# A change to a kernel

A Trainium2 kernel in raw Bass for eight cores. Each change is traced through the code before it is run; then its result is given, and at the end why.

## The inputs

From the reference program:

~~~python
kernel_name = 'mk_prb_d1_jaxref_2048_74f4a0'
def setup_inputs(seed: int = 0):
    np.random.seed(seed)
    _w = jnp.asarray
    def _L0_attn_setup():
        import jax, jax.numpy as jnp
        import numpy as np
        EPS = 1.1920929e-07
        def _rms(x):
            return x * jax.lax.rsqrt(jnp.mean(x * x, axis=-1, keepdims=True) + EPS)
        key = jax.random.key(seed)
        k0, k1, k2, k3 = jax.random.split(key, 4)
        B, S, D, DFF = (4, 2048, 2048, 8192)
        x = jax.random.normal(k0, (B, S, D), dtype=jnp.float32)
        w_qkv = jax.random.normal(k1, (3 * D, D), dtype=jnp.float32) * 0.02
        w_swiglu = jax.random.normal(k2, (2 * DFF, D), dtype=jnp.float32) * 0.02
        w_out = jax.random.normal(k3, (D, DFF), dtype=jnp.float32) * 0.02
        return {'x': x, 'w_qkv': w_qkv, 'w_swiglu': w_swiglu, 'w_out': w_out}
    _L0_attn_in = _L0_attn_setup()
    def _L0_ffn_setup():
        import jax, jax.numpy as jnp
        import numpy as np
        HIDDEN = 2048
        INTER = 8192
        SCALE = 64.0
        def fwht(x):
            orig_shape = x.shape
            n = orig_shape[-1]
            x = x.reshape(-1, n)
            h = 1
            while h < n:
                x = x.reshape(-1, n // (2 * h), 2, h)
                a, b = (x[:, :, 0, :], x[:, :, 1, :])
                x = jnp.stack([a + b, a - b], axis=2).reshape(-1, n)
                h *= 2
            return (x / jnp.sqrt(jnp.asarray(n, x.dtype))).reshape(orig_shape)
        key = jax.random.key(seed)
        ks = jax.random.split(key, 8)
        inp = jax.random.normal(ks[0], (4, 2048, HIDDEN), dtype=jnp.float32)
        SU_ug = jnp.where(jax.random.bernoulli(ks[1], 0.5, (HIDDEN,)), 1.0, -1.0).astype(jnp.float32)
        SU_dp = jnp.where(jax.random.bernoulli(ks[2], 0.5, (INTER,)), 1.0, -1.0).astype(jnp.float32)
        Wscale_ug = jax.random.uniform(ks[3], (2 * INTER,), jnp.float32, 0.5, 1.5)
        Wscale_dp = jax.random.uniform(ks[4], (HIDDEN,), jnp.float32, 0.5, 1.5)
        W_up = jax.random.normal(ks[5], (INTER, HIDDEN), dtype=jnp.float32) * 0.02
        W_gate = jax.random.normal(ks[6], (INTER, HIDDEN), dtype=jnp.float32) * 0.02
        W_down = jax.random.normal(ks[7], (HIDDEN, INTER), dtype=jnp.float32) * 0.02
        return {'input': inp, 'SU_ug': SU_ug, 'SU_dp': SU_dp, 'Wscale_ug': Wscale_ug, 'Wscale_dp': Wscale_dp, 'W_up': W_up, 'W_gate': W_gate, 'W_down': W_down}
    _L0_ffn_in = _L0_ffn_setup()
    _d = {
        "L0_attn_x": _L0_attn_in["x"],
        "L0_attn_w_qkv": _L0_attn_in["w_qkv"],
        "L0_attn_w_swiglu": _L0_attn_in["w_swiglu"],
        "L0_attn_w_out": _L0_attn_in["w_out"],
        "L0_ffn_SU_ug": _L0_ffn_in["SU_ug"],
        "L0_ffn_SU_dp": _L0_ffn_in["SU_dp"],
        "L0_ffn_Wscale_ug": _L0_ffn_in["Wscale_ug"],
        "L0_ffn_Wscale_dp": _L0_ffn_in["Wscale_dp"],
        "L0_ffn_W_up": _L0_ffn_in["W_up"],
        "L0_ffn_W_gate": _L0_ffn_in["W_gate"],
        "L0_ffn_W_down": _L0_ffn_in["W_down"],
    }
    _x0 = _d["L0_attn_x"]
    _d["L0_attn_x"] = jax.random.normal(jax.random.fold_in(jax.random.key(seed), 1), (2, 8192, 2048), dtype=_x0.dtype)
    del _x0
    return _d
~~~

## The kernel

This version passes the check below. Parts that the changes do not touch are left out, as marked.

~~~python
import numpy as np
import ml_dtypes
import concourse.bass as bass
import concourse.mybir as mybir
from contextlib import ExitStack
from concourse.bass_utils import run_bass_kernel_spmd
F32 = mybir.dt.float32
BF16 = mybir.dt.bfloat16
AF = mybir.ActivationFunctionType
ALU = mybir.AluOpType
D = 2048
T = 2048
NT = 4
TTK = 512
KCH = 16
NB = 48
NO = 16
# ... lines 18 to 27 left out
class Prog:
    def __init__(self, nc, es):
# ... lines 30 to 42 left out
        self.wdT = ap("wdT", [128, 128, 1024], F32, kind=inp)
# ... lines 44 to 52 left out
        self.xq_sp = ap("xq_sp", [NT, 128, KCH, TTK], BF16, kind=mid)
# ... lines 54 to 56 left out
        self.res_sp = ap("res_sp", [16, 128, T], F32, kind=mid)
        self.proj_sp = ap("proj_sp", [16, 128, T], F32, kind=mid)
        self.wdm_sp = ap("wdm_sp", [16, 128, 64 * 128], F32, kind=mid)
# ... lines 60 to 64 left out
        self.cmsk = sb("cmsk", [128, 4], F32)
# ... lines 66 to 73 left out
        self.bank = [es.enter_context(nc.psum_tensor(f"bank{i}", [128, TTK], F32)) for i in range(8)]
    def place(self, name, off, shape, dt):
        return self.nc.alloc_sbuf_tensor_at(name, shape, dt, offset=self.base + int(off))
    def at(self, name, kb, shape, dt):
        return self.place(name, (128 + kb) * KB, shape, dt)
    def sem(self, name):
        return self.es.enter_context(self.nc.semaphore(name))
    def sems(self, name, n):
        return [self.sem(f"{name}{i}") for i in range(n)]
    def w0(self, kc, c0, n):
        a = c0 // 512 * 8192 + kc * 512 + c0 % 512
        return self.big[:, a:a + n]
# ... lines 86 to 91 stand in the diff
        s = g.sem
        self.c_in = g.sems("f_c_in", 8)
        self.on_dv = s("f_on_dv")
        self.c_dv = s("f_c_dv")
        self.w_in = g.sems("f_w_in", 8)
        self.fm_in, self.tm_in = g.sems("f_fm_in", 5), g.sems("f_tm_in", 2)
# ... lines 98 to 103 stand in the diff
        self.os_dv, self.os_ac, self.ov_dv = s("o_os_dv"), s("o_os_ac"), s("o_ov_dv")
        self.odg_dv, self.ob_pe, self.ob_ac, self.os_st = s("o_dg_dv"), s("o_b_pe"), s("o_b_ac"), s("o_s_st")
        self.oxq_dv, self.oxq_st = s("o_xq_dv"), s("o_xq_st")
        self.rx_in, self.rx_dv, self.rx_st = g.sems("o_rx_in", 2), s("o_rx_dv"), g.sems("o_rx_st", 2)
        at = g.at
        self.xt = [at(f"f_xt{i}", 4 * i, [128, D], BF16) for i in range(2)]
        self.bco = at("f_bco", 8, [128, 512], F32)
        self.ot = [at(f"f_ot{i}", 10 + 2 * i, [128, TTK], F32) for i in range(2)]
        self.odg = at("f_odg", 10, [128, 640], F32)
        self.eye = at("f_eye", 14, [128, 128], F32)
        self.dg = at("f_dg", 14.5, [128, 128], F32)
        self.ones = at("f_ones", 15, [128, 128], F32)
        self.s0 = at("f_s0", 15.5, [128, 128], F32)
        self.acc_w = at("f_acc_w", 16, [128, D], F32)
        self.acc_kv = at("f_acc_kv", 24, [128, D], F32)
        self.xc = [at(f"f_xc{i}", 32 + 4 * i, [128, D], BF16) for i in range(5)]
        self.w = [at(f"f_w{i}", 52 + 4 * i, [128, D], BF16) for i in range(3)]
        self.wv = [at(f"f_wv{i}", 64 + 2 * i, [128, TTK], F32) for i in range(2)]
        self.rx = [at(f"f_rx{i}", 68 + 2 * i, [128, TTK], F32) for i in range(2)]
        self.junk = at("f_junk", 72, [128, TTK], BF16)
        self.smt = at("f_smt", 73, [128, 64], F32)
        self.bn = at("f_bn", 73.25, [128, 48], F32)
        self.os = at("f_os", 73.5, [128, 16], F32)
        self.xo = at("f_xo", 74, [128, D], BF16)
        self.tu = at("f_tu", 74, [128, 64], F32)
        self.tg = at("f_tg", 74.25, [128, 64], F32)
        self.td = at("f_td", 74.5, [128, 16], F32)
# ... lines 131 to 152 stand in the diff
                q.wait_ge(self.st_dv, 4 * (b - 1))
            q.dma_start(out=self.xt[b % 2][:, :], in_=g.xf_tm[b]).then_inc(self.tm_in[b % 2], 16)
        def weight(i):
            half, c = divmod(i, 4)
            q.dma_start(out=g.big[:, 8192 * i:8192 * i + 8192], in_=g.wqkvT[1 + half, c]
                        ).then_inc(self.w_in[i], 16)
        tm(0)
        fm(0)
# ... lines 161 to 185 stand in the diff
    def sync(self, s):
        g = self.g
        def rx_load(o, i):
            n = 4 * o + i
            if n >= 2:
                s.wait_ge(self.rx_st[n % 2], 16 * (n // 2))
            s.dma_start(out=self.rx[n % 2][:, :], in_=g.xo_fm[o][:, 512 * i:512 * i + 512]
                        ).then_inc(self.rx_in[n % 2], 16)
        s.dma_start(out=self.eye[:, :], in_=g.eye[:, :]).then_inc(self.c_in[7], 16)
        s.dma_start(out=g.h128sb[:, :], in_=g.h128in[:, :]).then_inc(self.c_in[0], 16)
        s.dma_start(out=g.cmsk[:, :], in_=g.cmask[:, :]).then_inc(self.c_in[1], 16)
        s.dma_start(out=self.sudp[:, :], in_=g.su_dp2[:, :]).then_inc(self.c_in[2], 16)
        s.dma_start(out=g.suug[:, :], in_=g.su_ug2[:, :]).then_inc(self.c_in[3], 16)
# ... lines 199 to 275 stand in the diff
            s.wait_ge(self.st_dv, 4 * b + 3)
            s.activation(self.sm(b, 4), self.sm(b, 2), AF.Ln).then_inc(self.sm_ac, 1)
            s.wait_ge(self.sm_ac, 2 * b + 1)
            s.activation(self.sm(b, 5), self.sm(b, 4), AF.Exp, scale=-0.5).then_inc(self.sm_ac, 1)
        def own_scale(o):
            a = 5 * o
            s.wait_ge(self.os_dv, 4 * (o + 1))
            s.activation(self.os[:, 4:5], self.os[:, 2:3], AF.Ln).then_inc(self.os_ac, 1)
            s.activation(self.os[:, 5:6], self.os[:, 3:4], AF.Ln).then_inc(self.os_ac, 1)
            s.wait_ge(self.os_ac, a + 2)
# ... lines 286 to 310 stand in the diff
            s.activation(self.sm(b, 11), self.sm(b, 10), AF.Ln, scale=1.0 / D,
                         bias=self.sm(b, 3)).then_inc(self.sg_ac, 1)
# ... lines 313 to 327 stand in the diff
                    s.wait_ge(self.rx_dv, 8 * o)
                s.copy(self.bco[:, :], self.ps_b[:, :]).then_inc(self.ob_ac, 1)
# ... lines 330 to 332 left out
                s.copy(self.s0[:, :], self.ps_b[:, 0:128]).then_inc(self.ob_ac, 1)
    def vector(self, v):
        g = self.g
        def stats(b):
            v.wait_ge(self.tm_in[b % 2], 16 * (b // 2 + 1))
            for c in range(4):
                m = v.bn_stats(self.bn[:, 6 * c:6 * c + 6], self.xt[b % 2][:, 512 * c:512 * c + 512])
            m.then_inc(self.st_dv, 1)
            v.wait_ge(self.st_dv, 4 * b + 1)
            v.bn_aggr(self.sm(b, 0, 2), self.bn[:, 0:24]).then_inc(self.st_dv, 1)
            v.wait_ge(self.st_dv, 4 * b + 2)
            v.tensor_scalar(self.sm(b, 2), self.sm(b, 1), 1.0 + EPS_RMS, EPS_RMS * EPS_LN,
                            ALU.mult, ALU.add).then_inc(self.st_dv, 1)
            v.wait_ge(self.st_dv, 4 * b + 3)
            v.tensor_single_scalar(self.sm(b, 3), self.sm(b, 2), EPS_RMS, ALU.mult
                                   ).then_inc(self.st_dv, 1)
            if b >= 1:
                v.wait_ge(self.mb_pe, b)
            v.tensor_scalar_mul(self.dg[:, :], self.eye[:, :], self.sm(b, 0)).then_inc(self.dg_dv, 1)
        def centre(b):
# ... lines 353 to 359 stand in the diff
            for c in range(4):
                m = v.bn_stats(self.bn[:, 24 + 6 * c:30 + 6 * c], self.xo[:, 512 * c:512 * c + 512])
            m.then_inc(self.os_dv, 1)
            v.wait_ge(self.os_dv, 4 * o + 1)
            v.bn_aggr(self.os[:, 0:2], self.bn[:, 24:48]).then_inc(self.os_dv, 1)
            v.wait_ge(self.os_dv, 4 * o + 2)
            v.tensor_scalar(self.os[:, 2:3], self.os[:, 1:2], 1.0 + EPS_RMS, EPS_RMS * EPS_LN,
                            ALU.mult, ALU.add).then_inc(self.os_dv, 1)
            v.tensor_single_scalar(self.os[:, 3:4], self.os[:, 1:2], EPS_LN, ALU.add
                                   ).then_inc(self.os_dv, 1)
        def own_rows(o):
            v.wait_ge(self.os_ac, 5 * (o + 1))
            v.tensor_mul(self.os[:, 7:8], self.os[:, 0:1], self.os[:, 6:7]).then_inc(self.ov_dv, 1)
            v.tensor_single_scalar(self.os[:, 8:9], self.os[:, 11:12], 1.0, ALU.add
                                   ).then_inc(self.ov_dv, 1)
            v.tensor_mul(self.os[:, 9:10], self.os[:, 0:1], self.os[:, 11:12]).then_inc(self.ov_dv, 1)
# ... lines 376 to 378 left out
            for r in range(5):
                v.tensor_scalar_mul(self.odg[:, 128 * r:128 * r + 128], self.eye[:, :],
                                    self.os[:, 6 + r:7 + r]).then_inc(self.odg_dv, 1)
        def bcast(r):
            return self.bco[:, 128 * r:128 * r + 128].unsqueeze(1).to_broadcast([128, 4, 128])
        def own_xq(o):
            v.wait_ge(self.ofm_in, 16 * (o + 1))
            v.wait_ge(self.ob_ac, 2 * (o + 1))
            for i in range(4):
# ... lines 388 to 390 left out
                v.tensor_mul(t, x, bcast(0)).then_inc(self.oxq_dv, 1)
                v.wait_ge(self.oxq_dv, 2 * n + 1)
                v.tensor_sub(x, t, bcast(1)).then_inc(self.oxq_dv, 1)
        def own_res(o, i):
            n = 4 * o + i
            v.wait_ge(self.rx_in[n % 2], 16 * (n // 2 + 1))
            x = self.rx[n % 2][:, :].rearrange("p (k t) -> p k t", k=4)
            v.tensor_mul(x, x, bcast(2)).then_inc(self.rx_dv, 1)
            v.wait_ge(self.rx_dv, 2 * n + 1)
            v.tensor_sub(x, x, bcast(3)).then_inc(self.rx_dv, 1)
        def consts():
            v.memset(g.onesm[:, :], 1.0)
            v.memset(g.onesf[:, :], 1.0)
            v.memset(g.eps[:, 0:1], EPS_RMS)
            v.memset(g.eps[:, 1:2], 1e-6)
            v.wait_ge(self.c_in[4], 16)
            v.tensor_single_scalar(g.combu[:, :], self.tu[:, :], 64.0, ALU.mult).then_inc(self.c_dv, 1)
            v.wait_ge(self.c_in[2], 16)
            v.wait_ge(self.c_dv, 1)
            v.tensor_mul(g.combu[:, :], g.combu[:, :], self.sudp[:, :]).then_inc(self.c_dv, 1)
            v.wait_ge(self.c_in[5], 16)
            v.tensor_single_scalar(g.combg[:, :], self.tg[:, :], 64.0, ALU.mult).then_inc(self.c_dv, 1)
            v.wait_ge(self.c_in[6], 16)
# ... lines 414 to 423 stand in the diff
                                   ).then_inc(self.v_dv, 1)
            v.wait_ge(self.v_dv, n + 1)
            acc = self.acc_kv[:, 512 * c:512 * c + 512]
            if b == 0:
                v.tensor_copy(acc, self.wv[n % 2][:, :]).then_inc(self.a_dv, 1)
            else:
                v.tensor_add(acc, acc, self.wv[n % 2][:, :]).then_inc(self.a_dv, 1)
        def weights(b):
# ... lines 432 to 437 stand in the diff
        v.wait_ge(self.c_in[7], 16)
# ... lines 439 to 448 stand in the diff
                centre(b + 1)
            if first is not None:
# ... lines 451 to 465 stand in the diff
    return 32 * t + 16 + j
def gq(t, j):
# ... lines 468 to 470 left out
class Own:
    def __init__(self, g, f):
        self.g, self.f = g, f
        s = g.sem
        self.xq_in = g.sems("w_xq_in", 4)
        self.wq_in = g.sems("w_wq_in", 4)
        self.c_pe, self.cp_ac, self.sq_ac = s("w_c_pe"), s("w_cp_ac"), s("w_sq_ac")
# ... lines 478 to 481 left out
        self.r_st, self.r_in = g.sems("w_r_st", 2), s("w_r_in")
        self.z_dv, self.z_ac, self.y_dv, self.y_st = s("w_z_dv"), s("w_z_ac"), s("w_y_dv"), g.sems("w_y_st", 2)
        at = g.at
        self.slot = [at(f"w_slot{i}", 16 * i, [128, KCH * TTK], BF16) for i in range(2)]
        self.kb = at("w_kb", 32, [128, KCH * TTK], BF16)
# ... lines 487 to 498 left out
        self.ps_v = [g.bank[4], g.bank[5], g.bank[2]]
# ... lines 500 to 514 left out
    def sync(self, s):
        g, f = self.g, self.f
        def tile(t, dst, sem):
            s.dma_start(out=dst[:, :], in_=g.xq_sp[t].rearrange("p k t -> p (k t)")).then_inc(sem, 16)
# ... lines 519 to 522 left out
        s.wait_ge(f.oxq_st, 16 * NO)
        s.wait_ge(f.rx_st[0], 16 * 2 * NO)
        s.wait_ge(f.rx_st[1], 16 * 2 * NO)
        s.wait_ge(f.st_dv, 4 * NB)
        s.wait_ge(f.cen_dv, NB)
# ... lines 528 to 558 left out
    def tensor(self, pe):
        g, f = self.g, self.f
        def sums(n):
            j = n % KCH
            pe.wait_ge(self.sq_ac, n + 1)
# ... lines 564 to 567 left out
        def carries():
            pe.wait_ge(f.aw_dv, NB)
            pe.wait_ge(f.a_dv, 4 * NB)
# ... lines 571 to 574 left out
        def normed(n, w, x, bank):
            if n >= 3:
                pe.wait_ge(self.cp_ac, n - 2)
                pe.wait_ge(self.sq_ac, n - 2)
# ... lines 579 to 581 left out
        for t in range(NT):
            pe.wait_ge(self.xq_in[t % 2], 16 * (t // 2 + 1))
            for j in range(KCH):
                n = 16 * t + j
                if n == 0:
                    pe.wait_ge(f.e_ac, 4 * NB)
# ... lines 588 to 624 left out
    def sigma(self, s, i):
# ... lines 626 to 628 left out
        s.activation(self.sig[:, :], self.ps_s[:, :], AF.Ln, scale=1.0 / D,
                     bias=self.g.eps[:, 0:1]).then_inc(self.sg_ac, 1)
# ... lines 631 to 635 left out
    def scalar(self, s):
# ... lines 637 to 643 left out
        def ratio(t, j):
# ... lines 645 to 649 left out
            s.activation(self.wc[n % 2][:, :], self.wc[n % 2][:, :], AF.Ln,
                         bias=self.g.eps[:, 1:2]).then_inc(self.rc_ac, 1)
# ... lines 652 to 654 left out
        def weight(t, j):
            n = 16 * t + j
            s.wait_ge(self.ks_dv, n + 1)
            s.activation(self.sl(self.kb, j), self.tmp[n % 2][:, :], AF.Exp).then_inc(self.x_ac, 1)
        for t in range(NT):
            for j in range(KCH):
# ... lines 661 to 663 left out
                else:
                    s.wait_ge(f.v_pe, 4 * NB)
# ... lines 666 to 714 left out
    def vector(self, v):
        g = self.g
        def scaled(t, j):
# ... lines 718 to 723 left out
            v.tensor_mul(self.tmp[n % 2][:, :], self.sl(self.kb, j), self.sig[:, :]).then_inc(self.ks_dv, 1)
        def value(t, j):
            n = 16 * t + j
            v.wait_ge(self.x_ac, n + 1)
            v.wait_ge(self.c_pe, gv(t, j) + 1)
            if n >= 8:
                v.wait_ge(self.sc_dv, 2 * (n - 7))
            v.tensor_mul(self.sl(self.wvr, n % 8), self.ps_v[n % 3][:, :], self.sl(self.kb, j)
                         ).then_inc(self.wv_dv, 1)
# ... lines 733 to 768 left out
        for t in range(1, NT):
            for j in range(8):
                self.query(v, t - 1, 2 * j)
                self.query(v, t - 1, 2 * j + 1)
                self.result(v, t - 1, 2 * j)
# ... lines 774 to 780 stand in the diff
def unit_done(n):
    m = n - WO
    if not 0 <= m < 3 * NPIECE or m % 3 == 0:
        return None
    return 2 * (m // 3) + m % 3 - 1
def xh_at(n, late):
    m = n - XO - late
    return m // 3 if m % 3 == 0 and 0 <= m < 3 * NXH else None
def slot_of(n):
    r, m = divmod(n, 192)
# ... lines 791 to 793 left out
class Ffn:
    def __init__(self, g, own):
# ... lines 796 to 798 left out
        self.w_in = g.sems("ff_w_in", RING)
        self.f_pe = s("ff_f_pe")
        self.sg_ac, self.mid_dv = s("ff_sg_ac"), s("ff_mid_dv")
# ... lines 802 to 815 stand in the diff
        self.ps_o = [g.bank[0], g.bank[1]]
        self.ps_h = [g.bank[3], g.bank[6]]
    def mid(self, k, t):
        return self.g.big[:, k * 1024 + t * TTK:k * 1024 + (t + 1) * TTK]
    def actt(self, k, t):
        return self.own.slot[1 - t][:, k * TTK:(k + 1) * TTK]
    @staticmethod
    def nmid(st, p, t):
        return 128 * (st // 2) + 2 * p + t
    @staticmethod
    def nout(st, oc, t):
        return 32 * (st // 2) + 2 * oc + t
    def gpsimd(self, q):
        g, own = self.g, self.own
        q.wait_ge(own.r_dv, 64)
        for n in range(NSLOT):
            st, h, i = slot_of(n)
            if n >= RING:
                q.wait_ge(self.f_pe, 2 * (n - RING + 1))
            if st in (0, 2):
                src = g.wswT[i]
            elif st in (4, 6):
                src = g.wugT[i]
            elif st in (1, 3):
# ... lines 840 to 846 stand in the diff
        g, own = self.g, self.own
        def act_load(src, h):
            for t in range(2):
                s.dma_start(out=own.slot[1 - t][:, :], in_=src[2 * h + t]).then_inc(self.act_in, 16)
        def base_load(m):
# ... lines 852 to 855 left out
            src = g.res_sp if st < 4 else g.proj_sp
            s.dma_start(out=self.ob[t][:, :], in_=src[oc][:, tt * TTK:(tt + 1) * TTK]).then_inc(self.b_in[t], 16)
        def store(m):
            st, oc, t = 2 * (m // 32) + 1, (m % 32) // 2, m % 2
            tt = 2 * (m // 32 % 2) + t
            s.wait_ge(self.ob_dv, m + 1)
# ... lines 862 to 871 stand in the diff
                s.wait_ge(self.xh_pe, 2 * x)
            s.dma_start(out=self.wb[0][:, :].rearrange("p (k t) -> p k t", k=KCH),
                        in_=g.xq_sp[tt][:, :, 64 * pc:64 * pc + 64]).then_inc(self.xh_in, 16)
            if x >= 2:
                s.wait_ge(self.xh_dv, 11 * (x - 2) + 3)
# ... lines 877 to 879 left out
        for n in range(NSLOT):
# ... lines 881 to 888 left out
            if x is not None and x + 1 < NXH:
                xh_load(x + 1)
            x = xh_at(n, 3)
            if x is not None:
                s.wait_ge(self.xh_dv, 11 * (x + 1))
# ... lines 894 to 902 stand in the diff
                    if st == 1:
                        act_load(g.y_sp, 1)
                    else:
                        s.wait_ge(self.xh_st, 16 * NXH)
# ... lines 907 to 909 left out
            if st % 2 == 1 and i % 4 == 3:
                oc = i // 4
                for t in range(2):
                    store(self.nout(st, oc, t))
# ... lines 914 to 938 stand in the diff
        g, own = self.g, self.own
        for n in range(NSLOT):
            st, h, i = slot_of(n)
            w = self.ring[n % RING]
            if i == 0 and st % 2 == 0 and st > 0:
                pe.wait_ge(self.act_in, 32 * (st // 2))
            pe.wait_ge(self.w_in[n % RING], 16 * (n // RING + 1))
            wk = lambda kc: w[:, kc * 128:(kc + 1) * 128]
# ... lines 947 to 973 left out
            if x is not None:
                pe.wait_ge(self.xh_dv, 11 * x + 1)
                if x == 0:
                    pe.wait_ge(own.sg_ac, 16)
                for c in range(2):
                    pe.matmul(self.ps_h[c][:, :], g.h128sb[:, :], self.wb[0][:, c * TTK:(c + 1) * TTK],
                              start=True, stop=True).then_inc(self.xh_pe, 1)
            u = unit_done(n - 1) if n >= 1 else None
            if u is not None and u >= NPIECE:
                k = u - NPIECE
                pe.wait_ge(self.wd_dv, 6 * (u + 1))
                if k >= 1:
                    pe.wait_ge(self.wd_ac, 2 * k)
                for c in range(2):
                    pe.matmul(self.ps_h[c][:, :], g.h128sb[:, :], self.wb[k % 2][:, c * TTK:(c + 1) * TTK],
# ... lines 989 to 994 stand in the diff
                own.sigma(s, 7)
            if st % 2 == 0 and i % 2 == 1:
                p = i // 2
                for t in range(2):
# ... lines 999 to 1004 left out
                    else:
                        s.activation(self.sg[t][:, :], self.ps_g[t][:, :], AF.Silu,
                                     scale=g.combg[:, p:p + 1]).then_inc(self.sg_ac, 1)
            if 1 <= n < 17:
                own.act_sigmoid(s, 48 + n - 1)
# ... lines 1010 to 1021 stand in the diff
            u, r = divmod(o, 6)
            s, d = divmod(r, 2)
            first = self.wx[2 * (u % 2)]
            other = self.wx[2 * (u % 2) + 1] if u < NPIECE else self.wx[1]
            src = other if s == 1 else first
            dst = first if s == 1 else other
            if s == 2 and u >= NPIECE:
                dst = self.wb[u % 2]
                if u < NPIECE + 2:
                    v.wait_ge(self.wm_st[1], 16 * 64)
                else:
                    v.wait_ge(self.wd_pe, 2 * (u - NPIECE - 1))
            if r == 0 and 2 <= u <= NPIECE + 1:
                v.wait_ge(self.wm_st[u % 2 if u < NPIECE else 0], 16 * (min(u, NPIECE) // 2))
            width = 128 * 2 ** s
            i3 = src[:, :].rearrange("p (b two w) -> p b two w", two=2, w=width)
            o3 = dst[:, :].rearrange("p (b two w) -> p b two w", two=2, w=width)
            if o == 0:
                v.wait_ge(self.xh_dv, 11 * NXH)
            if r == 0:
                v.wait_ge(self.wd_in[u % 2], 16 * (u // 2 + 1))
            if o >= 1:
                v.wait_ge(self.wd_dv, o - d)
            if d == 0:
                v.tensor_add(o3[:, :, 0, :], i3[:, :, 0, :], i3[:, :, 1, :]).then_inc(self.wd_dv, 1)
            else:
                v.tensor_sub(o3[:, :, 1, :], i3[:, :, 0, :], i3[:, :, 1, :]).then_inc(self.wd_dv, 1)
        def xh_scale(x):
            v.wait_ge(self.xh_in, 32 * (x + 1))
            w = self.wb[0][:, :].rearrange("p (k t) -> p k t", k=KCH)
            v.tensor_mul(w, w, g.suug[:, :].unsqueeze(2).to_broadcast([128, KCH, 64])
                         ).then_inc(self.xh_dv, 1)
        def xh_leave(x, c):
            v.wait_ge(self.xh_pe, 2 * x + c + 1)
            s0 = self.s0[:, 64 * (x % 2):64 * (x % 2) + 64].unsqueeze(1).to_broadcast([128, 8, 64])
            v.tensor_mul(self.wx[0][:, c * TTK:(c + 1) * TTK].rearrange("p (k t) -> p k t", k=8),
                         self.ps_h[c][:, :].rearrange("p (k t) -> p k t", k=8), s0
                         ).then_inc(self.xh_dv, 1)
        def xh_stage(x, r):
            src = self.wx[r % 2]
            dst = self.wb[1] if r == 3 else self.wx[1 - r % 2]
            if r == 3 and x >= 1:
                v.wait_ge(self.xh_st, 16 * x)
            i3 = src[:, :].rearrange("p (b two w) -> p b two w", two=2, w=64 * 2 ** r)
            o3 = dst[:, :].rearrange("p (b two w) -> p b two w", two=2, w=64 * 2 ** r)
            v.wait_ge(self.xh_dv, 11 * x + 3 + 2 * r)
            v.tensor_add(o3[:, :, 0, :], i3[:, :, 0, :], i3[:, :, 1, :]).then_inc(self.xh_dv, 1)
            v.tensor_sub(o3[:, :, 1, :], i3[:, :, 0, :], i3[:, :, 1, :]).then_inc(self.xh_dv, 1)
# ... lines 1070 to 1153 left out
def _tile_w(wT):
    K, O = wT.shape
    kc, oc = K // 128, O // 128
    t = wT.reshape(kc, 128, oc, 128).transpose(2, 1, 0, 3)
    return np.ascontiguousarray(t)
def _prep_inputs(L0_attn_x, L0_attn_w_qkv, L0_attn_w_swiglu, L0_attn_w_out,
# ... lines 1160 to 1177 left out
    wdT = f(np.asarray(L0_ffn_W_down, np.float32).reshape(16, 128, 8, 8, 128)
# ... lines 1179 to 1197 left out
        m.update(xf_fm=xf_fm, xf_tm=xf_tm, xo_fm=f(xfm[b, NO * l:NO * l + NO]),
                 xo_tm=f(xtm[b, NO * l:NO * l + NO]), cmask=cm)
# ... lines 1200 to 1210 left out
~~~

## The check

Each version is built for the chip and then run in the instruction-level simulator with its race detector on. The run must end, and the outputs must be finite and agree with the reference within bounds. A version can fail by a data race, a semaphore race, a deadlock, NaN or inf, wrong values, a read of memory that it has not written, or a refusal by the build. The simulator fills memory that was never written with NaN and refuses most reads of bytes that still belong to an earlier tile.

## Change 1, to the kernel above

~~~diff
--- before.py
+++ after.py
@@ -86,6 +86,7 @@
     def w1(self, kc, c0, n):
         a = 32768 + c0 // 512 * 8192 + kc * 512 + c0 % 512
         return self.big[:, a:a + n]
+LEAD = 3
 class Foreign:
     def __init__(self, g):
         self.g = g
@@ -98,6 +99,7 @@
         self.st_dv, self.sm_ac = s("f_st_dv"), s("f_sm_ac")
         self.dg_dv, self.mb_pe = s("f_dg_dv"), s("f_mb_pe")
         self.cen_dv = s("f_cen_dv")
+        self.kr_ac = s("f_kr_ac")
         self.k_pe, self.sq_ac, self.sg_ac, self.e_ac = s("f_k_pe"), s("f_sq_ac"), s("f_sg_ac"), s("f_e_ac")
         self.v_pe, self.v_dv, self.a_dv, self.aw_dv = s("f_v_pe"), s("f_v_dv"), s("f_a_dv"), s("f_aw_dv")
         self.otm_in, self.ofm_in = s("o_tm_in"), s("o_fm_in")
@@ -131,22 +133,20 @@
         self.sudp = at("f_sudp", 74.75, [128, 64], F32)
         self.ps_k = g.bank[0:4]
         self.ps_v = g.bank[4:6]
-        self.ps_m = g.bank[6][:, 0:128]
-        self.ps_b = g.bank[7]
+        self.ps_m = [g.bank[6 + i][:, 0:128] for i in range(2)]
+        self.ps_b = g.bank[6]
     def sm(self, b, k, n=1):
         c = 16 * (b % 4) + k
         return self.smt[:, c:c + n]
     @staticmethod
-    def own_first(b):
-        return (b - 3) // 2 if b >= 3 and b % 2 == 1 and (b - 3) // 2 < NO else None
-    @staticmethod
-    def own_second(b):
-        return (b - 4) // 2 if b >= 4 and b % 2 == 0 and (b - 4) // 2 < NO else None
+    def own_at(b, step):
+        o, r = divmod(b - 5 - step, 2)
+        return o if r == 0 and 0 <= o < NO else None
     def gpsimd(self, q):
         g = self.g
         def fm(b):
             if b >= 5:
-                q.wait_ge(self.v_pe, 4 * (b - 4))
+                q.wait_ge(self.v_pe, 4 * max(b - 4, LEAD))
             q.dma_start(out=self.xc[b % 5][:, :], in_=g.xf_fm[b]).then_inc(self.fm_in[b % 5], 16)
         def tm(b):
             if b >= 2:
@@ -161,25 +161,34 @@
         weight(0)
         tm(1)
         fm(1)
-        for i in range(1, 4):
-            weight(i)
-        for i in range(4, 8):
-            weight(i)
-            if i == 4:
-                fm(2)
-                tm(2)
-        for b in range(NB):
+        tm(2)
+        fm(2)
+        weight(1)
+        weight(2)
+        weight(3)
+        tm(3)
+        fm(3)
+        weight(4)
+        weight(5)
+        tm(4)
+        fm(4)
+        weight(6)
+        weight(7)
+        for b in range(5, 7):
+            tm(b)
+            fm(b)
+        for b in range(LEAD + 1, NB):
             if b + 3 < NB:
                 fm(b + 3)
                 tm(b + 3)
-            o = self.own_first(b + 1)
+            o = self.own_at(b + 1, 0)
             if o is not None:
                 if o == 0:
                     q.wait_ge(self.c_dv, 4)
                 else:
                     q.wait_ge(self.oxq_st, 16 * o)
                 q.dma_start(out=self.xo[:, :], in_=g.xo_tm[o]).then_inc(self.otm_in, 16)
-            o = self.own_first(b)
+            o = self.own_at(b, 0)
             if o is not None:
                 q.wait_ge(self.os_dv, 4 * o + 1)
                 q.dma_start(out=self.xo[:, :], in_=g.xo_fm[o]).then_inc(self.ofm_in, 16)
@@ -199,77 +208,105 @@
         s.dma_start(out=self.tu[:, :], in_=g.wscu2[:, :]).then_inc(self.c_in[4], 16)
         s.dma_start(out=self.tg[:, :], in_=g.wscg2[:, :]).then_inc(self.c_in[5], 16)
         s.dma_start(out=self.td[:, :], in_=g.wscdp2[:, :]).then_inc(self.c_in[6], 16)
-        for b in range(NB):
-            o = self.own_first(b)
+        def rx_store(o, i):
+            n = 4 * o + i
+            s.wait_ge(self.rx_dv, 2 * (n + 1))
+            s.dma_start(out=g.res_sp[4 * i:4 * i + 4, :, 128 * o:128 * o + 128].rearrange(
+                "c p t -> p c t"),
+                in_=self.rx[n % 2][:, :].rearrange("p (c t) -> p c t", c=4)
+                ).then_inc(self.rx_st[n % 2], 16)
+        rx_load(0, 0)
+        rx_load(0, 1)
+        for b in range(LEAD + 1, NB):
+            o, x, r = (self.own_at(b, i) for i in range(3))
+            if x is not None:
+                s.wait_ge(self.oxq_dv, 8 * (x + 1))
+                s.dma_start(out=g.xq_sp[x // 4][:, :, 128 * (x % 4):128 * (x % 4) + 128],
+                            in_=self.xo[:, :].rearrange("p (k t) -> p k t", k=KCH)
+                            ).then_inc(self.oxq_st, 16)
+                for i in range(2):
+                    rx_store(x, i)
+                    rx_load(x, i + 2)
+            if r is not None:
+                for i in range(2, 4):
+                    rx_store(r, i)
+                    if r + 1 < NO:
+                        rx_load(r + 1, i - 2)
             if o is not None:
-                rx_load(o, 0)
-                rx_load(o, 1)
                 s.wait_ge(self.ob_ac, 2 * (o + 1))
                 s.dma_start(out=g.s0_sp[o], in_=self.s0[:, :]).then_inc(self.os_st, 16)
-            o = self.own_second(b)
-            if o is not None:
-                s.wait_ge(self.oxq_dv, 8 * (o + 1))
-                s.dma_start(out=g.xq_sp[o // 4][:, :, 128 * (o % 4):128 * (o % 4) + 128],
-                            in_=self.xo[:, :].rearrange("p (k t) -> p k t", k=KCH)
-                            ).then_inc(self.oxq_st, 16)
-                for i in range(4):
-                    n = 4 * o + i
-                    s.wait_ge(self.rx_dv, 2 * (n + 1))
-                    s.dma_start(out=g.res_sp[4 * i:4 * i + 4, :, 128 * o:128 * o + 128].rearrange(
-                        "c p t -> p c t"),
-                        in_=self.rx[n % 2][:, :].rearrange("p (c t) -> p c t", c=4)
-                        ).then_inc(self.rx_st[n % 2], 16)
-                    if i < 2:
-                        rx_load(o, i + 2)
     def tensor(self, pe):
         g = self.g
-        def keys(b):
-            pe.wait_ge(self.cen_dv, b + 1)
-            for c in range(4):
-                if b == 0:
-                    pe.wait_ge(self.w_in[c], 16)
-                else:
-                    pe.wait_ge(self.e_ac, 4 * (b - 1) + c + 1)
-                for kc in range(KCH):
-                    m = pe.matmul(self.ps_k[c][:, :], self.xc[b % 5][:, 128 * kc:128 * kc + 128],
-                                  g.w0(kc, 512 * c, 512), start=(kc == 0), stop=(kc == KCH - 1))
-                m.then_inc(self.k_pe, 1)
+        def keys(b, c, bank):
+            for kc in range(KCH):
+                m = pe.matmul(bank[:, :], self.xc[b % 5][:, 128 * kc:128 * kc + 128],
+                              g.w0(kc, 512 * c, 512), start=(kc == 0), stop=(kc == KCH - 1))
+            m.then_inc(self.k_pe, 1)
+        def values(b, c, n):
+            if n >= 2:
+                pe.wait_ge(self.v_dv, n - 1)
+            for kc in range(KCH):
+                m = pe.matmul(self.ps_v[n % 2][:, :], self.xc[b % 5][:, 128 * kc:128 * kc + 128],
+                              g.w1(kc, 512 * c, 512), start=(kc == 0), stop=(kc == KCH - 1))
+            m.then_inc(self.v_pe, 1)
         def spread(b):
             pe.wait_ge(self.dg_dv, b + 1)
-            if b >= 1:
-                pe.wait_ge(self.cen_dv, b)
-            pe.matmul(self.ps_m, self.ones[:, :], self.dg[:, :], start=True, stop=True
+            if b >= 2:
+                pe.wait_ge(self.cen_dv, b - 1)
+            o = self.own_at(b - 3, 0)
+            if o is not None:
+                pe.wait_ge(self.ob_ac, 2 * (o + 1))
+            pe.matmul(self.ps_m[b % 2], self.ones[:, :], self.dg[:, :], start=True, stop=True
                       ).then_inc(self.mb_pe, 1)
         def own_spread(o, i):
             pe.wait_ge(self.odg_dv, 5 * (o + 1))
+            pe.wait_ge(self.cen_dv, 2 * o + 7)
             if o or i:
                 pe.wait_ge(self.ob_ac, 2 * o + i)
             w = 128 if i else 512
             pe.matmul(self.ps_b[:, 0:w], self.ones[:, :], self.odg[:, 512 * i:512 * i + w],
                       start=True, stop=True).then_inc(self.ob_pe, 1)
-        def values(b, o):
-            for c in range(4):
-                n = 4 * b + c
-                if o is not None and c >= 2:
-                    own_spread(o, c - 2)
-                if b == 0:
-                    pe.wait_ge(self.w_in[4 + c], 16)
-                if n >= 2:
-                    pe.wait_ge(self.v_dv, n - 1)
-                for kc in range(KCH):
-                    m = pe.matmul(self.ps_v[n % 2][:, :], self.xc[b % 5][:, 128 * kc:128 * kc + 128],
-                                  g.w1(kc, 512 * c, 512), start=(kc == 0), stop=(kc == KCH - 1))
-                m.then_inc(self.v_pe, 1)
         pe.wait_ge(self.on_dv, 1)
         spread(0)
         spread(1)
-        for b in range(NB):
-            keys(b)
-            if b + 2 < NB:
-                spread(b + 2)
-            if b >= 1:
-                values(b - 1, self.own_first(b))
-        values(NB - 1, None)
+        for c in range(4):
+            pe.wait_ge(self.w_in[c], 16)
+            for b in range(LEAD):
+                n = LEAD * c + b
+                if c == 0:
+                    pe.wait_ge(self.cen_dv, b + 1)
+                if n >= 4:
+                    pe.wait_ge(self.kr_ac, n - 3)
+                keys(b, c, self.ps_k[n % 4])
+                if c == 0 and b == 0:
+                    spread(2)
+            if c == 2:
+                spread(3)
+        pe.wait_ge(self.cen_dv, LEAD + 1)
+        for c in range(4):
+            pe.wait_ge(self.w_in[4 + c], 16)
+            for b in range(LEAD):
+                values(b, c, LEAD * c + b)
+            if c == 0:
+                pe.wait_ge(self.kr_ac, 4 * LEAD)
+            keys(LEAD, c, self.ps_k[c])
+            if c == 2:
+                spread(4)
+        for b in range(LEAD + 1, NB + 1):
+            if b < NB:
+                pe.wait_ge(self.cen_dv, b + 1)
+                for c in range(4):
+                    pe.wait_ge(self.e_ac, 4 * (b - 1) + c + 1)
+                    keys(b, c, self.ps_k[c])
+                if b == LEAD + 1:
+                    spread(5)
+                if b + 2 < NB:
+                    spread(b + 2)
+            o = self.own_at(b, 0)
+            for c in range(4):
+                if o is not None and c >= 2:
+                    own_spread(o, c - 2)
+                values(b - 1, c, 4 * (b - 1) + c)
     def scalar(self, s):
         g = self.g
         def scale(b):
@@ -286,25 +323,13 @@
             s.activation(self.os[:, 6:7], self.os[:, 4:5], AF.Exp, scale=-0.5).then_inc(self.os_ac, 1)
             s.activation(self.os[:, 11:12], self.os[:, 5:6], AF.Exp, scale=-0.5).then_inc(self.os_ac, 1)
             s.activation(self.os[:, 12:13], self.os[:, 4:5], AF.Exp, scale=0.5).then_inc(self.os_ac, 1)
-        def square(b, c):
-            s.wait_ge(self.k_pe, 4 * b + c + 1)
-            if b or c:
-                s.wait_ge(self.sq_ac, 4 * b + c)
-            s.activation(self.junk[:, :], self.ps_k[c][:, :], AF.Square,
+        def square(b, c, n, bank):
+            s.wait_ge(self.k_pe, n + 1)
+            if n:
+                s.wait_ge(self.sq_ac, n)
+            s.activation(self.junk[:, :], bank[:, :], AF.Square,
                          accum_out=self.sm(b, 6 + c)).then_inc(self.sq_ac, 1)
-        scale(0)
-        scale(1)
-        for b in range(NB):
-            square(b, 0)
-            square(b, 1)
-            if b + 2 < NB:
-                scale(b + 2)
-            square(b, 2)
-            o = self.own_first(b)
-            if o is not None:
-                own_scale(o)
-            square(b, 3)
-            s.wait_ge(self.sq_ac, 4 * (b + 1))
+        def factor(b):
             s.activation(self.junk[:, 0:4], self.sm(b, 6, 4), AF.Copy,
                          accum_out=self.sm(b, 10)).then_inc(self.sg_ac, 1)
             s.wait_ge(self.sg_ac, 3 * b + 1)
@@ -313,15 +338,44 @@
             s.wait_ge(self.sg_ac, 3 * b + 2)
             s.activation(self.sm(b, 12), self.sm(b, 11), AF.Exp, scale=-0.5).then_inc(self.sg_ac, 1)
             s.wait_ge(self.sg_ac, 3 * b + 3)
-            if b == 0:
-                s.wait_ge(self.c_in[1], 16)
-            if b >= 3:
-                s.wait_ge(self.v_dv, 4 * (b - 2))
-                s.wait_ge(self.aw_dv, b - 2)
+        def weight(b, c, src):
+            s.activation(self.w[b % 3][:, 512 * c:512 * c + 512], src, AF.Exp,
+                         scale=self.sm(b, 12), bias=g.cmsk[:, b // 16:b // 16 + 1]).then_inc(self.e_ac, 1)
+        for b in range(LEAD):
+            scale(b)
+        for c in range(4):
+            for b in range(LEAD):
+                n = LEAD * c + b
+                square(b, c, n, self.ps_k[n % 4])
+                s.copy(self.w[b][:, 512 * c:512 * c + 512], self.ps_k[n % 4][:, :]).then_inc(self.kr_ac, 1)
+        s.wait_ge(self.c_in[1], 16)
+        s.wait_ge(self.sq_ac, 4 * LEAD)
+        s.wait_ge(self.kr_ac, 4 * LEAD)
+        for b in range(LEAD):
+            factor(b)
             for c in range(4):
-                s.activation(self.w[b % 3][:, 512 * c:512 * c + 512], self.ps_k[c][:, :], AF.Exp,
-                             scale=self.sm(b, 12), bias=g.cmsk[:, b // 16:b // 16 + 1]
-                             ).then_inc(self.e_ac, 1)
+                weight(b, c, self.w[b][:, 512 * c:512 * c + 512])
+        scale(LEAD)
+        for b in range(LEAD, NB):
+            square(b, 0, 4 * b, self.ps_k[0])
+            square(b, 1, 4 * b + 1, self.ps_k[1])
+            if b == LEAD:
+                scale(4)
+            elif b == LEAD + 1:
+                scale(5)
+            if b > LEAD and b + 2 < NB:
+                scale(b + 2)
+            square(b, 2, 4 * b + 2, self.ps_k[2])
+            o = self.own_at(b, 0)
+            if o is not None:
+                own_scale(o)
+            square(b, 3, 4 * b + 3, self.ps_k[3])
+            s.wait_ge(self.sq_ac, 4 * (b + 1))
+            factor(b)
+            s.wait_ge(self.v_dv, 4 * max(b - 2, LEAD))
+            s.wait_ge(self.aw_dv, b - 2)
+            for c in range(4):
+                weight(b, c, self.ps_k[c][:, :])
             if o is not None:
                 s.wait_ge(self.ob_pe, 2 * o + 1)
                 if o >= 1:
@@ -353,7 +407,7 @@
             v.wait_ge(self.mb_pe, b + 1)
             v.wait_ge(self.fm_in[b % 5], 16 * (b // 5 + 1))
             x = self.xc[b % 5][:, :].rearrange("p (k t) -> p k t", k=KCH)
-            v.tensor_sub(x, x, self.ps_m.unsqueeze(1).to_broadcast([128, KCH, 128])
+            v.tensor_sub(x, x, self.ps_m[b % 2].unsqueeze(1).to_broadcast([128, KCH, 128])
                          ).then_inc(self.cen_dv, 1)
         def own_stats(o):
             v.wait_ge(self.otm_in, 16 * (o + 1))
@@ -414,10 +468,8 @@
             v.tensor_single_scalar(g.combdp[:, :], self.td[:, :], 64.0, ALU.mult).then_inc(self.c_dv, 1)
             v.wait_ge(self.c_in[0], 16)
             v.wait_ge(self.c_in[3], 16)
-        def value(b, c):
-            n = 4 * b + c
+        def value(b, c, n):
             v.wait_ge(self.v_pe, n + 1)
-            v.wait_ge(self.e_ac, n + 1)
             v.wait_ge(self.sm_ac, 2 * (b + 1))
             v.scalar_tensor_tensor(self.wv[n % 2][:, :], self.ps_v[n % 2][:, :], self.sm(b, 5),
                                    self.w[b % 3][:, 512 * c:512 * c + 512], ALU.mult, ALU.mult
@@ -432,6 +484,7 @@
             if b == 0:
                 v.tensor_copy(self.acc_w[:, :], self.w[0][:, :]).then_inc(self.aw_dv, 1)
             else:
+                v.wait_ge(self.aw_dv, b)
                 v.tensor_add(self.acc_w[:, :], self.acc_w[:, :], self.w[b % 3][:, :]
                              ).then_inc(self.aw_dv, 1)
         v.memset(self.ones[:, :], 1.0).then_inc(self.on_dv, 1)
@@ -439,10 +492,28 @@
         stats(0)
         stats(1)
         centre(0)
-        for b in range(NB + 1):
+        stats(2)
+        centre(1)
+        centre(2)
+        consts()
+        stats(3)
+        centre(3)
+        v.wait_ge(self.e_ac, 4 * LEAD)
+        for b in range(LEAD):
+            weights(b)
+        for c in range(4):
+            for b in range(LEAD):
+                value(b, c, LEAD * c + b)
+            if c == 1:
+                stats(4)
+            if c == 2:
+                centre(4)
+        for b in range(LEAD + 1, NB + 1):
+            if b == LEAD + 1:
+                stats(5)
             if b + 2 < NB:
                 stats(b + 2)
-            first, second = self.own_first(b), self.own_second(b)
+            first, second, third = (self.own_at(b, i) for i in range(3))
             if first is not None:
                 own_stats(first)
             if b + 1 < NB:
@@ -451,15 +522,14 @@
                 own_rows(first)
             if second is not None:
                 own_xq(second)
-            if b == 0:
-                consts()
-            if b >= 1:
-                v.wait_ge(self.e_ac, 4 * b)
-                weights(b - 1)
-                for c in range(4):
-                    value(b - 1, c)
-                    if second is not None:
-                        own_res(second, c)
+            v.wait_ge(self.e_ac, 4 * b)
+            weights(b - 1)
+            for c in range(4):
+                value(b - 1, c, 4 * (b - 1) + c)
+                if second is not None and c % 2 == 1:
+                    own_res(second, c // 2)
+                if third is not None and c < 2:
+                    own_res(third, 2 + c)
 def gk(t, j):
     return 32 * t + j
 def gv(t, j):
@@ -774,7 +844,7 @@
                 self.result(v, t - 1, 2 * j + 1)
 NSLOT = 768
 NPIECE = 128
-RING = 5
+RING = 4
 NXH = 32
 XO = 18
 WO = XO + 3 * NXH + 3
@@ -802,14 +872,14 @@
         self.b_in, self.ob_dv, self.ob_st = g.sems("ff_b_in", 2), s("ff_ob_dv"), g.sems("ff_ob_st", 2)
         self.xh_in, self.xh_dv, self.xh_pe, self.xh_st = s("xh_in"), s("xh_dv"), s("xh_pe"), s("xh_st")
         self.wm_st, self.wd_in, self.wd_dv = g.sems("ff_wm_st", 2), g.sems("ff_wd_in", 2), s("ff_wd_dv")
-        self.wd_pe, self.wd_ac, self.wd_st = s("ff_wd_pe"), s("ff_wd_ac"), s("ff_wd_st")
+        self.wd_pe, self.wd_ac, self.wd_st = s("ff_wd_pe"), s("ff_wd_ac"), g.sems("ff_wd_st", 2)
         at = g.at
-        self.ring = [at(f"ff_ring{i}", kb, [128, 2048], BF16) for i, kb in enumerate((52, 56, 60, 64, 48))]
+        self.ring = [at(f"ff_ring{i}", kb, [128, 2048], BF16) for i, kb in enumerate((52, 56, 60, 64))]
         self.sg = [at(f"ff_sg{i}", 32 + 2 * i, [128, TTK], F32) for i in range(2)]
         self.ob = [at(f"ff_ob{i}", 36 + 2 * i, [128, TTK], F32) for i in range(2)]
         self.wx = [at(f"ff_wx{i}", kb, [128, 1024], F32) for i, kb in enumerate((40, 44, 68, 72))]
         self.wb = [at(f"ff_wb{i}", 72 + 2 * i, [128, 1024], BF16) for i in range(2)]
-        self.we = at("ff_we", 76, [128, 1024], BF16)
+        self.we = [at(f"ff_we{i}", kb, [128, 1024], BF16) for i, kb in enumerate((76, 48))]
         self.s0 = at("ff_s0", 76, [128, 128], F32)
         self.ps_u = [g.bank[4], g.bank[5]]
         self.ps_g = [g.bank[2], g.bank[7]]
@@ -840,7 +910,8 @@
                 src = g.woutT[i // 4][:, 16 * (i % 4):16 * (i % 4) + 16, :]
             else:
                 if st == 5 and i % 4 == 0:
-                    q.wait_ge(self.wd_st, 16 * 8 * (i // 4 + 1))
+                    for k in range(2):
+                        q.wait_ge(self.wd_st[k], 16 * 4 * (i // 4 + 1))
                 src = g.wdh_sp[i // 4][:, 2048 * (i % 4):2048 * (i % 4) + 2048]
             q.dma_start(out=self.ring[n % RING][:, :], in_=src).then_inc(self.w_in[n % RING], 16)
     def sync(self, s):
@@ -862,10 +933,6 @@
             dst = g.proj_sp[oc][:, tt * TTK:(tt + 1) * TTK] if st < 4 else g.out_fm[oc * 128:(oc + 1) * 128,
                                                            tt * TTK:(tt + 1) * TTK]
             s.dma_start(out=dst, in_=self.ob[t][:, :]).then_inc(self.ob_st[t], 16)
-        def unit_load(u):
-            src = g.wdT[u] if u < NPIECE else g.wdm_sp[(u - NPIECE) // 8][
-                :, 1024 * (u % 8):1024 * (u % 8) + 1024]
-            s.dma_start(out=self.wx[2 * (u % 2)][:, :], in_=src).then_inc(self.wd_in[u % 2], 16)
         def xh_load(x):
             tt, pc = divmod(x, 8)
             if x >= 1:
@@ -894,9 +961,6 @@
                 s.dma_start(out=g.xh_sp[x // 8][:, :, 64 * (x % 8):64 * (x % 8) + 64],
                             in_=self.wb[1][:, :].rearrange("p (k t) -> p k t", k=KCH)
                             ).then_inc(self.xh_st, 16)
-                if x == NXH - 1:
-                    unit_load(0)
-                    unit_load(1)
             if st % 2 == 1 and i == 0:
                 if st < 7:
                     s.wait_ge(self.f_pe, 2 * n)
@@ -914,25 +978,12 @@
                 if oc < 15:
                     for t in range(2):
                         base_load(self.nout(st, oc + 1, t))
-            u = unit_done(n)
-            if u is not None:
-                s.wait_ge(self.wd_dv, 6 * (u + 1))
-                if u >= NPIECE - 2 and u <= NPIECE:
-                    for i in range(2):
-                        s.wait_ge(self.wm_st[i], 16 * (63 if u < NPIECE else 64))
-                if u + 2 < 2 * NPIECE:
-                    unit_load(u + 2)
-                if u < NPIECE:
-                    s.dma_start(out=g.wdm_sp[u // 8].rearrange("p (a k o) -> p a k o", a=8, k=8)[
-                        :, :, u % 8, :],
-                        in_=self.wx[2 * (u % 2) + 1][:, :].rearrange("p (a o) -> p a o", a=8)
-                        ).then_inc(self.wm_st[u % 2], 16)
             u = unit_done(n - 2) if n >= 2 else None
             if u is not None and u >= NPIECE:
                 k = u - NPIECE
                 s.wait_ge(self.wd_ac, 2 * (k + 1))
                 s.dma_start(out=g.wdh_sp[k // 8][:, 1024 * (k % 8):1024 * (k % 8) + 1024],
-                            in_=self.we[:, :]).then_inc(self.wd_st, 16)
+                            in_=self.we[k % 2][:, :]).then_inc(self.wd_st[k % 2], 16)
         s.wait_ge(self.ob_st[0], 16 * 64)
         s.wait_ge(self.ob_st[1], 16 * 64)
     def tensor(self, pe):
@@ -989,6 +1040,10 @@
                               start=True, stop=True).then_inc(self.wd_pe, 1)
     def scalar(self, s):
         g, own = self.g, self.own
+        def unit_load(u):
+            src = g.wdT[u] if u < NPIECE else g.wdm_sp[(u - NPIECE) // 8][
+                :, 1024 * (u % 8):1024 * (u % 8) + 1024]
+            s.dma_start(out=self.wx[2 * (u % 2)][:, :], in_=src).then_inc(self.wd_in[u % 2], 16)
         for n in range(NSLOT):
             st, h, i = slot_of(n)
             if n == 0:
@@ -1010,12 +1065,29 @@
             u = unit_done(n - 1) if n >= 1 else None
             if u is not None and u >= NPIECE:
                 k = u - NPIECE
-                if k >= 1:
-                    s.wait_ge(self.wd_st, 16 * k)
+                if k >= 2:
+                    s.wait_ge(self.wd_st[k % 2], 16 * (k // 2))
                 for c in range(2):
                     s.wait_ge(self.wd_pe, 2 * k + c + 1)
-                    s.activation(self.we[:, c * TTK:(c + 1) * TTK], self.ps_h[c][:, :], AF.Copy,
+                    s.activation(self.we[k % 2][:, c * TTK:(c + 1) * TTK], self.ps_h[c][:, :], AF.Copy,
                                  scale=C2).then_inc(self.wd_ac, 1)
+            if n == WO - 2:
+                s.wait_ge(self.xh_dv, 11 * NXH)
+                unit_load(0)
+                unit_load(1)
+            u = unit_done(n)
+            if u is not None:
+                s.wait_ge(self.wd_dv, 6 * (u + 1))
+                if u >= NPIECE - 2 and u <= NPIECE:
+                    for i in range(2):
+                        s.wait_ge(self.wm_st[i], 16 * (63 if u < NPIECE else 64))
+                if u + 2 < 2 * NPIECE:
+                    unit_load(u + 2)
+                if u < NPIECE:
+                    s.dma_start(out=g.wdm_sp[u // 8].rearrange("p (a k o) -> p a k o", a=8, k=8)[
+                        :, :, u % 8, :],
+                        in_=self.wx[2 * (u % 2) + 1][:, :].rearrange("p (a o) -> p a o", a=8)
+                        ).then_inc(self.wm_st[u % 2], 16)
     def vector(self, v):
         g, own = self.g, self.own
         def transform(o):
~~~

### Trace

1. The hunks in order.
 - `LEAD = 3` and the semaphore `kr_ac` are new.
 - `ps_m` becomes two halves, banks 6 and 7; `ps_b` moves from bank 7 to bank 6; `own_at` replaces `own_first` and `own_second`.
 - gpsimd: loads reordered; `fm` waits `4 * max(b - 4, LEAD)`.
 - sync: rx loads and stores spread over three steps.
 - tensor: blocks 0 to 2 run with the column piece c outermost, banks taken as `n % 4`; block 3 is interleaved with their values.
 - scalar: keys of blocks 0 to 2 are copied to `w`, then exponentiated in place; `scale(4)` and `scale(5)` are placed by hand.
 - vector: lead values run c outermost, with `stats(4)` after c=1 and `centre(4)` after c=2; `value` loses its `e_ac` wait; `weights` gains an `aw_dv` wait; own work runs in three steps.
 - Ffn: RING 5 to 4, `we` doubled (76 and 48), `wd_st` doubled, unit loads and wdm stores moved from sync to scalar.

2. Start-up order, as a deadlock question. Vector runs stats 0, 1, centre 0, stats 2, centre 1, 2, consts, stats 3, centre 3. PE runs spread 0, 1, then keys(0,0) behind `cen_dv` 1, then spread(2) behind `dg_dv` 3 and `cen_dv` 1. stats(2) needs `mb_pe` 2, which spread(1) gave. centre(2) needs `mb_pe` 3, from spread(2). spread(3) comes after c=2 and needs `dg_dv` 4; stats(3) sits ahead of vector's wait for `e_ac` 12. No cycle here.

3. Key banks in the lead. keys n=4 writes bank 0 behind `kr_ac` 1. Scalar runs square(n) and then the copy of n from the same bank, and the copy increments `kr_ac`. ScalarE is strict FIFO per the Trainium skill's PSUM page, and the square stands earlier on that queue. Last trip: n=11 waits `kr_ac` 8. Block 3 waits `kr_ac` 12 once at c=0, which frees all four banks. The in-place Exp on `w[b]` follows `s.wait_ge(self.kr_ac, 4 * LEAD)`. The bf16 rounding of three key blocks before Exp is small.

4. `junk` and the sums. square waits `sq_ac` n. factor(0) comes after `sq_ac` 12, and factor(1) comes after factor(0)'s closing wait on `sg_ac` 3. Squares of block 3 follow factor(2)'s wait for `sg_ac` 9. Ordered.

5. Bank 6 is now shared by even spreads and `ps_b`. For o=0, own_spread runs in PE trip b=5 behind `cen_dv` 7, so centre(6), the last reader of bank 6, is finished. Next on bank 6 is spread(8), for which `own_at(5, 0)` is 0, so it waits `ob_ac` 2; both copies out are then done. Middle trip o=8: `cen_dv` 23 covers centre(22), and spread(24) waits `ob_ac` 18. Bank 7 sees only odd spreads, guarded by `cen_dv` b-1. Closed by `pe.wait_ge(self.cen_dv, 2 * o + 7)` and the `ob_ac` wait in spread.

6. The `xc` ring. fm(5) writes `xc[0]`; values of block 0 run until n=9, and the wait is `v_pe` 12, so all lead values are past. fm(8) writes `xc[3]` behind `v_pe` 16, the end of values(3). Keys stand earlier on PE's queue, and the skill states that matmuls complete in program order. This holds.

7. `smt` holds four blocks: `c = 16 * (b % 4) + k` on a `[128, 64]` tensor. Block 4 therefore has the columns of block 0. Who still needs block 0's columns when block 4 writes them?
 - `stats(4)` writes columns 0 to 3. Readers of block 0's columns 0 to 3 are scale(0), factor(0) (bias `sm(b, 3)`) and vector itself. Vector waited `e_ac` 12 first, which is after factor(0). Safe.
 - `scale(4)` writes columns 4 and 5 on scalar. Column 5 is read by `value(0, c)`: `self.sm(b, 5)` is the scalar operand of `scalar_tensor_tensor`.

8. Does anything hold `scale(4)` back until value(0,3)? Vector's lead loop with `value(b, c, LEAD * c + b)` gives n = 0, 1, 2 for c=0, then 3, 4, 5 for c=1, then `stats(4)`; afterwards come n=6 (block 0, c=2), 7, 8, `centre(4)`, n=9 (block 0, c=3), 10, 11. So value(0,2) and value(0,3) come after `stats(4)`.
 scale(4) waits `st_dv` 4·4+3 = 19, which `stats(4)`'s third increment gives. Ahead of it on scalar stand square(3,0) and square(3,1), waiting `k_pe` 13 and 14. `k_pe` 14 is keys(3,1), which PE runs after values n=3, 4, 5; the last of those waited `v_dv` 4. So the whole history before scale(4) covers vector up to `stats(4)`, that is n=5, and nothing later.
 scale(4) then does Ln into column 4, waits `sm_ac` 9, and does Exp into `sm(4, 5)`, the very bytes of `sm(0, 5)`.

9. Does value's own wait help? `v.wait_ge(self.sm_ac, 2 * (b + 1))` is 2 for block 0, a floor that scale(0) already met; it does not keep scale(4) out. value(0,2) also waits `v_pe` 7, from PE's values(0,2), issued after keys(3,1), so 16 matmuls still have to run while scalar needs only two small activations once `st_dv` reaches 19. Nothing orders the write of column 5 against the two reads, and by timing the write probably lands first, so value(0,2) and value(0,3) would take block 4's factor. The lines of `scale` are printed whole; no `v_dv` wait is in it. The `v_dv` wait of trip b=3, `4 * max(b - 2, LEAD)` = 12, comes only after the squares and factor(3), later than scale(4) on scalar.

10. The neighbours of that slot. scale(5) writes block 1's column 5; it waits `st_dv` 23 from stats(5), which vector runs after n=11. Safe. scale(6) in trip b=4 needs stats(6), later still. In the steady loop, scale(b+2) shares the slot of block b-2, whose values precede stats(b+2) on vector. Only block 4 against block 0 is exposed.

11. Own work. For o=1, the copy into `bco` at b=7 waits `rx_dv` 8. Vector's `third` for o=0 at b=7 does own_res(0,2) and (0,3) after values c=0 and c=1, before own_spread on PE blocks c=2 and c=3. No cycle. rx_load(0,2) follows rx_store(0,0) and its `rx_st` wait.

12. Ffn. RING 4 uses 52, 56, 60, 64; the freed 48 takes `we[1]`. we[k%2] waits `wd_st[k%2]` 16·(k//2), so k=2 waits for the store of k=0. The st=5 gate waits 64 on each semaphore for the eight pieces of group 0. unit_load(0) at n=115 waits `xh_dv` 352; the last xh store is handled by sync at n=114. unit_load(128), issued at u=126, waits 63 stores on each `wm_st`, which covers units 0 to 125. Vector's driving loop is left out, so its exact interleave is not judged.

13. Weighing: the build and start-up look sound, and no cycle was found. Steps 7 to 9 give an unordered write and read of `smt` column 5 between scalar and vector, present on every schedule as a missing order; wrong values in two column pieces of block 0 would follow from the same fault, behind it. The forecast is that the race detector reports a data race on `smt` between scale(4) and value(0, 2) or value(0, 3).

Verdict before the run: it fails with a data race (chance of passing: 5 in 100).

### Result

The version failed with a data race.

~~~text
RaceCondition: Single-core race (core 0)
READ(f_smt_69) without proper synchronization with prior op WRITE(f_smt_69) which is Activation instruction #57, but this READ is only synchronized with Activation instructions through #51.
Prior Instruction I-49220 : ACT Activation out=[dt.float32@f_smt_69_set+5:[[64, 128], [1, 1]]] in=[dt.float32@f_smt_69_set+4:[[64, 128], [1, 1]], 0, -0.5, 0] func=ActivationFunctionType.Exp  update:S[f_sm_ac]++1
Current Instruction I-39459 : DVE TensorScalarPtr out=[dt.float32@f_wv0_64_set:[[512, 128], [1, 512]]] in=[dt.float32@bank4_set:[[512, 128], [1, 512]], dt.float32@f_smt_69_set+5:[[64, 128], [1, 1]], dt.bfloat16@f_w0_61_set+1024:[[2048, 128], [1, 512]]] op0=AluOpType.mult reverse0=False op1=AluOpType.mult reverse1=False apply_transpose=False is_tensor_scalar_addr=False is_scalar_tensor_tensor=True is_tensor_tensor_scan=False negate_second_output=False  update:S[f_v_dv]++1
~~~

## Trying a fix

Steps 8 and 9 found it: the Exp writing `f_smt` column 5 is `scale(4)`; the `bank4`, `w0`+1024 read is value(0, 2). A repair must cover value(0, 3) too: `v_dv` 10. Likewise, scalar's unit loads lost the sync ring's order behind the last `wb[1]` store; await `xh_st`.

~~~diff
--- before.py
+++ after.py
@@ -361,4 +361,5 @@
             square(b, 1, 4 * b + 1, self.ps_k[1])
             if b == LEAD:
+                s.wait_ge(self.v_dv, 3 * LEAD + 1)
                 scale(4)
             elif b == LEAD + 1:
@@ -1074,4 +1075,5 @@
             if n == WO - 2:
                 s.wait_ge(self.xh_dv, 11 * NXH)
+                s.wait_ge(self.xh_st, 16 * NXH)
                 unit_load(0)
                 unit_load(1)
~~~

`v_dv` 10 is given by value(0, 3), the last reader of block 0's column 5. Vector reaches it through centre(4) and spread(4); neither needs `scale(4)`, so no cycle appears. The `xh_st` wait counts all 32 stores, the last issued by sync at n=114, before vector overwrites `wb[1]` through `wx[3]`. Left-out waits in Own around banks 6 and 7, and the reuse of offset 48, remain the main risk. Chance of passing: 77 in 100.

The patched version passed the check.

The run confirms that the two waits together pass; neither was tested alone, and the patched version was not run on a chip. The `v_dv` 10 wait cures the fault. It gives up overlap: `square(3, 2)` and the Ln now wait too, though only the Exp into column 5 needs it. Both unit loads wait for `xh_st`, though only `wx[3]` overlaps `wb[1]`. That second fault, stated flatly, rests partly on vector's left-out driving loop.

## Why change 1 failed

A write that reuses bytes of a slot must be ordered, directly or through a chain of waits, after their last reader on the other engine. In the kernel before the change `stats(b+2)`, which releases `scale(b+2)`, followed the values of block b-2 on the vector queue.

A chip is exposed too: the Trainium skill's overview says engines synchronise only through semaphores, so block 4's factor could scale block 0's values. Not run.

The trace in hindsight. Steps 7 to 9 decided it, and they hold. The message confirms the pair with `value(0, 2)`; the partner `value(0, 3)` was not reported.

Step 12 is an omission. The last xh store reads `wb[1]` at 74, inside `wx[3]` at 72, which unit 1's transform writes. `unit_load(1)`, now on scalar, waits only `xh_dv` 352, and no printed wait of the failing version on that path covers `xh_st` 512. The patched version adds that wait before `unit_load(0)`. That fault is likely and was not run alone. Step 12's own remark on the vector driving loop rests on left-out lines.

To carry over. When a change interleaves the start of a later block with unfinished reads of earlier ones, take each slot index such as `b % 4`, list the last reader of each of the old block's columns in the new order, and find the wait, or the chain of waits, that holds the other engine's first write to the same bytes behind it.
